# A change to a kernel

A Trainium2 kernel in raw Bass. Each change is traced through the code before it is run; then its result is given, and at the end why.

## The inputs

From the reference program:

~~~python
kernel_name = 'mk_macaron_d1_jaxref_r8_d56d55'
_drawn_inputs = setup_inputs
def setup_inputs(seed: int=0):
    np.random.seed(seed)
    _w = jnp.asarray
    def _L0_attn_setup():
        import jax, jax.numpy as jnp
        import numpy as np
        import math
        N_EMBD = 128
        N_HEAD = 16
        BLOCK_SIZE = 128
        B, T = (4, 128)
        key = jax.random.key(seed)
        ks = jax.random.split(key, 7)
        C = N_EMBD
        return {'x': jax.random.normal(ks[0], (B, T, C), dtype=jnp.float32), 'Wqk': jax.random.normal(ks[1], (C, 2 * C), dtype=jnp.float32) * 0.02, 'bqk': jnp.zeros((2 * C,), dtype=jnp.float32), 'Wgate': jax.random.normal(ks[2], (C, N_HEAD), dtype=jnp.float32) * 0.02, 'bgate': jnp.zeros((N_HEAD,), dtype=jnp.float32), 'Wproj': jax.random.normal(ks[3], (C, C), dtype=jnp.float32) * 0.02, 'bproj': jnp.zeros((C,), dtype=jnp.float32)}
    _L0_attn_in = _L0_attn_setup()
    def _L0_ffn_setup():
        import jax, jax.numpy as jnp
        import numpy as np
        B, T, D, E = (4, 128, 128, 8)
        HD = 4 * D
        key = jax.random.key(seed)
        k1, k2, k3, k4 = jax.random.split(key, 4)
        std = 0.5 * D ** (-0.5)
        bound = 3.0 ** 0.5 * std
        x = jax.random.normal(k1, (B, T, D), dtype=jnp.float32)
        router_w = jax.random.normal(k2, (E, D), dtype=jnp.float32) * 0.02
        expert_fc = jax.random.uniform(k3, (E, D, HD), dtype=jnp.float32, minval=-bound, maxval=bound)
        expert_proj = jax.random.normal(k4, (E, D, HD), dtype=jnp.float32) * 0.02
        return {'x': x, 'router_w': router_w, 'expert_fc': expert_fc, 'expert_proj': expert_proj}
    _L0_ffn_in = _L0_ffn_setup()
    _d = {'L0_attn_x': _L0_attn_in['x'], 'L0_attn_Wqk': _L0_attn_in['Wqk'], 'L0_attn_bqk': _L0_attn_in['bqk'], 'L0_attn_Wgate': _L0_attn_in['Wgate'], 'L0_attn_bgate': _L0_attn_in['bgate'], 'L0_attn_Wproj': _L0_attn_in['Wproj'], 'L0_attn_bproj': _L0_attn_in['bproj'], 'L0_ffn_router_w': _L0_ffn_in['router_w'], 'L0_ffn_expert_fc': _L0_ffn_in['expert_fc'], 'L0_ffn_expert_proj': _L0_ffn_in['expert_proj']}
    _x0 = _d['L0_attn_x']
    _d['L0_attn_x'] = jax.random.normal(jax.random.fold_in(jax.random.key(seed), 1), (8, 512, 128), dtype=_x0.dtype)
    del _x0
    return _d
def setup_inputs(seed=0):
    import zlib
    import numpy as np
    out = dict(_drawn_inputs(seed))
    spreads = {'L0_attn_bqk': (0.0, 0.8), 'L0_attn_bgate': (0.0, 0.8), 'L0_attn_bproj': (0.0, 0.1)}
    factors = {'L0_attn_Wqk': 8.0, 'L0_attn_Wgate': 8.0, 'L0_attn_Wproj': 8.0}
    for name, (base, spread) in spreads.items():
        noise = np.random.default_rng([zlib.crc32(name.encode()), seed]).standard_normal(out[name].shape)
        drawn = base * np.exp(spread * noise) if base else spread * noise
        out[name] = jnp.asarray(drawn.astype(out[name].dtype))
    for name, factor in factors.items():
        out[name] = (out[name] * factor).astype(out[name].dtype)
    return out
~~~

## The kernel

This version passes the check below. Parts that the changes do not touch are left out, as marked.

~~~python
import concourse.bass as bass
from concourse import mybir
from contextlib import ExitStack
B, T, C = 8, 512, 128
N_TILES = B * T // 128
N_HEADS, HEAD = 16, 8
WINDOWS = [max(4, 128 // 2 ** h) for h in range(N_HEADS)]
DENSE = 4
LIGHT = N_HEADS - DENSE
LC = LIGHT * HEAD
SHIFTS = 4
E, HID = 8, 512
KT = HID // 128
HALVES = 2
TH = N_TILES // HALVES
BH = B // HALVES
NBH = TH + E - 1
NB = HALVES * NBH
SCALE = HEAD ** -0.5
EPS = 1e-5
BIG = 1e30
NP = NB // 2
CROSS = NBH // 2
LQ, DK, LK, GL = 0, LC, LC + DENSE * HEAD, LC + C
QKG = LC + C + N_HEADS
UNITS = 7
GROUP = list(range(0, TH + 1, 2))
GROUPS, RG = len(GROUP) - 1, 2
FIRST = (slice(0, TH // 2), slice(TH // 2, TH))
OUT_BANK = (2, 6)
PAD = 8
PREV = [min(w, 128) for w in WINDOWS[:DENSE]]
SCORE_AT = []
for h in range(DENSE):
    SCORE_AT.append((h // 2, 0 if h % 2 == 0 else 128 + PREV[h - 1]))
BANK_COLS = [sum(128 + PREV[h] for h in (0, 1)), sum(128 + PREV[h] for h in (2, 3))]
CONST = {"ident": 128, "below": 128, "first_of_ties": E, "block_no": NBH, "full_blocks": TH,
# ... lines 38 to 42 left out
CONST_COLS = _at
SOON = CONST_AT["mask_first"][0]
def macaron(nc, x_in, w_qkg, b_qkg, w_q4, w_k4, b_q4, b_k4, w_proj, b_proj, w_router, w_fc, w_out, consts, out):
    f32, bf16, i32, u32 = mybir.dt.float32, mybir.dt.bfloat16, mybir.dt.int32, mybir.dt.uint32
    ALU, ACT, AX = mybir.AluOpType, mybir.ActivationFunctionType, mybir.AxisListType
    ds = bass.ds
    ctx = ExitStack()
    with ctx:
        def sb(name, shape, dt=f32):
            return ctx.enter_context(nc.sbuf_tensor(name, shape, dt))
        def sem(name):
            return ctx.enter_context(nc.semaphore(name))
        bank = [ctx.enter_context(nc.psum_tensor(f"bank{i}", [128, 512], f32)) for i in range(8)]
# ... lines 56 to 78 left out
        def const(name):
            a, b = CONST_AT[name]
            return cst[:, a:b]
# ... lines 82 to 88 left out
        before = sb("before", [128, E, TH])
# ... lines 90 to 127 left out
        P = sb("P", [128, 2, DENSE, 256])
        PT = sb("PT", [128, 2, DENSE, 2, 128])
# ... lines 130 to 139 left out
        rows_d = nc.dram_tensor("rows_d", [NB * 128, C], f32, kind="Internal")
        y_d = nc.dram_tensor("y_d", [NB * 128, C], f32, kind="Internal")
        k_d = nc.dram_tensor("k_d", [PAD + B * T, LC], f32, kind="Internal")
# ... lines 143 to 149 left out
        att_w_s = sem("attention_weights_loaded")
# ... lines 151 to 154 left out
        xres_s = sem("residual_updated")
        cent_s = sem("rows_centred")
        sq_s = sem("squares_ready")
        var_s = sem("squares_summed")
# ... lines 159 to 177 left out
        bias_s = sem("output_bias_added")
# ... lines 179 to 207 left out
        def span(h):
            return slice(h * TH, (h + 1) * TH)
        def probs_after(i, n):
            return 16 * i + 4 + 2 * n
        def batch(i):
            return slice(4 * i, 4 * i + 4)
        def len_of(tiles):
            return tiles.stop - tiles.start
        def runs(lo, hi, alone):
            cuts = sorted({lo, hi, *(c for a in alone for c in (a, a + 1) if lo <= c <= hi)})
            return list(zip(cuts, cuts[1:]))
        def ahead(i, n, k):
            i, n = i + (n + k) // UNITS, (n + k) % UNITS
            return (i, n) if i < B else None
        def unit(n):
            if n == 0:
                return 0, [(h, h * 128, 128) for h in range(DENSE)]
            t, k = (n + 1) // 2, (n - 1) % 2
            return t, [(h, SCORE_AT[h][1], 128 + PREV[h]) for h in (2 * k, 2 * k + 1)]
        block = ctx.enter_context(nc.Block())
        def normalise_batch(eng, i):
            eng.wait_ge(rstd_s, 6 if i >= BH else 4 + i // 2)
            if i:
                eng.wait_ge(a_px_s, i)
            eng.tensor_tensor(xb[:, :, :], xn[:, ds(i * 4, 4), :],
                              rstd[:, ds(i * 4, 4)].unsqueeze(2).to_broadcast([128, 4, C]), ALU.mult).then_inc(xb_s, 1)
        def light_products(eng, i, u):
            lq = qkg[:, u, :, LQ:LQ + LC]
            eng.wait_ge(ks_s[u], (i // 2 + 1) * 32 * SHIFTS)
            if i:
                eng.wait_ge(lsc_s, i)
            eng.tensor_tensor(prod4[:, :, :, :], ks4[:, u, :, :, :],
                              lq[:, :, 0:HEAD].unsqueeze(1).to_broadcast([128, SHIFTS, 4, HEAD]), ALU.mult)
            eng.tensor_tensor(prod[:, :, :, :], ks[:, u, :, :, :],
                              lq.unsqueeze(1).to_broadcast([128, SHIFTS, 4, LC]), ALU.mult).then_inc(lprod_s, 1)
        def light_parts(eng, i, u):
            eng.wait_ge(lp_s, i + 1)
            eng.tensor_tensor(part4[:, :, :, :].rearrange("p s t d -> p (s t) d"),
                              ks4[:, u, :, :, :].rearrange("p s t d -> p (s t) d"),
                              pl4[:, 0:SHIFTS, :, 0].rearrange("p s t -> p (s t)").unsqueeze(2).to_broadcast(
                                  [128, SHIFTS * 4, HEAD]), ALU.mult)
            eng.tensor_tensor(part[:, :, :, :].rearrange("p s t (h d) -> p (s t h) d", d=HEAD),
                              ks[:, u, :, :, :].rearrange("p s t (h d) -> p (s t h) d", d=HEAD),
                              pl4[:, SHIFTS:, :, :].rearrange("p s t h -> p (s t h)").unsqueeze(2).to_broadcast(
                                  [128, SHIFTS * 4 * LIGHT, HEAD]), ALU.mult).then_inc(lpart_s, 1)
        @block.sync
        def _(sp):
            for n, tiles in enumerate((*FIRST, span(1))):
                sp.dma_start(x[:, tiles, :], x_v[:, tiles, :]).then_inc(x_in_s[n], 16)
                if n == 0:
                    sp.dma_start(cst[:, 0:SOON], consts[:, 0:SOON]).then_inc(const_s, 16)
                    sp.dma_start(wr[:, :], w_router).then_inc(route_w_s, 16)
            sp.dma_start(cst[:, SOON:], consts[:, SOON:]).then_inc(late_const_s, 16)
            sp.wait_ge(cleared_s, 1)
            for h in range(HALVES):
                sp.dma_start(rows_d[h * NBH * 128:(h + 1) * NBH * 128, :].rearrange("(p n) c -> p n c", p=128),
                             yg[:, 0:NBH, :]).then_inc(zero_s, 16)
            sp.dma_start(k_d[0:PAD, :], yg[0:PAD, 0, 0:LC]).then_inc(zero_s, 16)
            sp.dma_start(fc[:, :, :], w_fc.rearrange("e d h -> d e h")).then_inc(ffn_w_s, 16)
            sp.dma_start(wo[:, :, :, :].rearrange("p e k d -> p (e k) d"),
                         w_out.rearrange("e (k p) d -> p (e k) d", p=128)).then_inc(ffn_w_s, 16)
            for dst, src in ((wqkg, w_qkg), (wq4, w_q4), (wk4, w_k4), (bq4, b_q4), (bk4, b_k4), (wproj, w_proj)):
                sp.dma_start(dst[:, :], src).then_inc(att_w_s, 16)
            sp.dma_start(bqkg[:, :], b_qkg.to_broadcast([128, QKG])).then_inc(att_w_s, 16)
            sp.dma_start(bproj[:, :], b_proj.to_broadcast([128, C])).then_inc(att_w_s, 16)
            def load(j):
                sp.dma_start(xs[:, :, :], rows_d[ds(j * 256, 256), :].rearrange("(u p) c -> p u c", p=128)
                             ).then_inc(ld_s, 16)
            def store(f, j, v):
                sp.wait_ge(y_s, 2 * j + (2 * NP * f + v + 1))
                sp.dma_start(y_d[ds(j * 256 + v * 128, 128), :], ys[:, v, :]).then_inc(st_s[v], 16)
            def ffn(f):
                scattered = 16 * TH * (f + 1)
                def step(j, first=False, last=False):
                    if not first:
                        store(f, j - 1, 1)
                    if not last:
                        sp.wait_ge(px_s, j + (NP * f + 2))
                        load(j + 2)
                    store(f, j, 0)
                sp.wait_ge(scat_s[0], scattered)
                load(0)
                sp.wait_ge(px_s, NP * f + 1)
                load(1)
                step(0, first=True)
                with sp.Fori(1, CROSS - 2) as j:
                    step(j)
                sp.wait_ge(scat_s[1], scattered)
                with sp.Fori(CROSS - 2, NP - 2) as j:
                    step(j)
                step(NP - 2, last=True)
                step(NP - 1, last=True)
                store(f, NP - 1, 1)
            def keys(i, u):
                sp.wait_ge(qkg_s, 2 * i + 2)
                sp.dma_start(k_d[ds(i * T + PAD, T), :].rearrange("(t p) c -> p t c", p=128),
                             qkg[:, u, :, LK:LK + LC]).then_inc(kw_s, 16)
                sp.wait_ge(kw_s, i * 16 + 16)
                for s in range(SHIFTS):
                    sp.dma_start(ks[:, u, s, :, :],
                                 k_d[ds(i * T + (PAD + s + 1 - SHIFTS), T), :].rearrange("(t p) c -> p t c", p=128)
                                 ).then_inc(ks_s[u], 16)
                for s in range(SHIFTS):
                    sp.dma_start(ks4[:, u, s, :, :],
                                 k_d[ds(i * T + (PAD + s + 1 - 2 * SHIFTS), T), 0:HEAD].rearrange(
                                     "(t p) c -> p t c", p=128)).then_inc(ks_s[u], 16)
            ffn(0)
            sp.wait_ge(zero_s, 48)
            for i in range(B):
                keys(i, i % 2)
            ffn(1)
            sp.wait_ge(xres_s, 5)
            sp.dma_start(out_v[:, span(0), :], x[:, span(0), :]).then_inc(out_s, 16)
            for i in range(BH, B):
                sp.wait_ge(xres_s, i - BH + 6)
                sp.dma_start(out_v[:, 4 * i:4 * i + 4, :], x[:, 4 * i:4 * i + 4, :]).then_inc(out_s, 16)
            sp.wait_ge(out_s, 16 * (1 + BH))
        @block.gpsimd
        def _(pool):
            pool.memset(yg[:, 0:NBH, :], 0.0).then_inc(cleared_s, 1)
            pool.memset(ones[:, :], 1.0).then_inc(cleared_s, 1)
            pool.memset(P[:, :, :, :], 0.0).then_inc(cleared_s, 1)
            pool.memset(sc[:, :, :, :], -BIG).then_inc(cleared_s, 1)
            def scatter(f, h):
                pool.wait_ge(slot_s, HALVES * f + h + 1)
                for t in range(h * TH, (h + 1) * TH):
                    pool.indirect_dma_start(
                        out=rows_d[:, :], out_offset=bass.IndirectOffsetOnAxis(ap=slot[:, t:t + 1].bitcast(u32), axis=0),
                        in_=xn[:, t, :], in_offset=None).then_inc(scat_s[h], 16)
            def gather(f, h):
                for v in range(2):
                    pool.wait_ge(st_s[v], 16 * (NP * f + (CROSS + 1 if h == 0 else NP)))
                for t in range(h * TH, (h + 1) * TH):
                    pool.indirect_dma_start(
                        out=yg[:, t, :], out_offset=None, in_=y_d[0:(h + 1) * NBH * 128, :],
                        in_offset=bass.IndirectOffsetOnAxis(ap=slot[:, t:t + 1].bitcast(u32), axis=0)
                    ).then_inc(gath_s[t // 4], 16)
            def squares(n, tiles):
                pool.wait_ge(cent_s, n + 1)
                pool.wait_ge(var_s, n)
                pool.tensor_tensor(sq[:, 0:len_of(tiles), :], xn[:, tiles, :], xn[:, tiles, :], ALU.mult).then_inc(sq_s, 1)
            def add_output_bias(h):
                pool.wait_ge(att_w_s, 16 * 8)
                pool.tensor_tensor(x[:, span(h), :], x[:, span(h), :],
                                   bproj[:, :].unsqueeze(1).to_broadcast([128, TH, C]), ALU.add).then_inc(bias_s, 1)
            def window(i):
                if i > 0:
                    light_products(pool, i, i % 2)
                if i + 2 < B:
                    normalise_batch(pool, i + 2)
                if i == 1:
                    squares(5, span(1))
                if i + 1 < B:
                    light_parts(pool, i, i % 2)
                if i == 1:
                    add_output_bias(1)
            pool.wait_ge(zero_s, 48)
            scatter(0, 0)
            scatter(0, 1)
            gather(0, 0)
            squares(3, FIRST[0])
            normalise_batch(pool, 0)
            gather(0, 1)
            squares(4, FIRST[1])
            add_output_bias(0)
            for i in range(B):
                window(i)
            scatter(1, 0)
            scatter(1, 1)
            gather(1, 0)
            gather(1, 1)
        @block.scalar
        def _(act):
            act.preload_act_table(ACT.Exp)
            def squares(n, tiles):
                act.wait_ge(cent_s, n + 1)
                if n:
                    act.wait_ge(var_s, n)
                act.activation(sq[:, 0:tiles.stop - tiles.start, :], xn[:, tiles, :], ACT.Square).then_inc(sq_s, 1)
            def route_copy(f, h, g, banks):
                m = (HALVES * f + h) * GROUPS + g
                w = 128 * (GROUP[g + 1] - GROUP[g])
                act.wait_ge(rt_px_s, m + 1)
                if m >= 2:
                    act.wait_ge(logit_s, m - 1)
                act.activation(rT[:, m % 2, 0:w], bank[banks[g % 2]][:, 0:w], ACT.Copy).then_inc(rt_T_s, 1)
            def copy_rows(f, j, v):
                if v == 0:
                    act.wait_ge(px_s, j + (NP * f + 1))
                act.activation(xT[:, v, :], bank[5][:, v * 128:(v + 1) * 128], ACT.Copy).then_inc(xT_s, 1)
            its_expert = [act.alloc_register(f"expert_of_block{v}") for v in range(2)]
            def load_expert(j, v):
                act.reg_load(its_expert[v], expert[0:1, ds(2 * j + v, 1)])
            def copy_weights(v):
                e = act.snap(its_expert[v], min_val=0, max_val=E - 1)
                act.activation(fcb[:, v, :], fc[:, ds(e, 1), :].rearrange("p e h -> p (e h)"), ACT.Copy)
            def squares_of(f, j, v):
                act.wait_ge(r_s, 2 * j + (2 * NP * f + v + 1))
                block_h = hT[:, v, :, :].rearrange("p k c -> p (k c)")
                act.activation(block_h, block_h, ACT.Square).then_inc(hT_s, 1)
            def ffn_step(f, j, left=2):
                if left == 0:
                    squares_of(f, j, 0)
                    squares_of(f, j, 1)
                    return
                act.wait_ge(h_s, 2 * j + (2 * NP * f + 1))
                copy_weights(0)
                squares_of(f, j, 0)
                load_expert(j + 1, 1)
                copy_rows(f, j + 1, 0)
                act.wait_ge(h_s, 2 * j + (2 * NP * f + 2))
                copy_weights(1)
                copy_rows(f, j + 1, 1)
                if left > 1:
                    load_expert(j + 2, 0)
                squares_of(f, j, 1)
            def ffn(f, work):
                for v in range(2):
                    load_expert(0, v)
                    copy_weights(v)
                    copy_rows(f, 0, v)
                load_expert(1, 0)
                for lo, hi in runs(0, NP - 2, work):
                    if hi > lo + 1:
                        with act.Fori(lo, hi) as j:
                            ffn_step(f, j)
                    else:
                        ffn_step(f, lo)
                ffn_step(f, NP - 2, left=1)
                for w in work.get(NP - 1, ()):
                    w()
                ffn_step(f, NP - 1, left=0)
            def copy_batch(i):
                act.wait_ge(a_px_s, i + 1)
                act.activation(xnT[:, i % 2, :], bank[6][:, :], ACT.Copy).then_inc(a_xT_s, 1)
            def copy_queries(i, heads):
                act.wait_ge(q_s, i + 1)
                for h in heads:
                    act.activation(qT[:, i % 2, h, :], bank[7][:, :], ACT.Identity, bias=bq4s[:, h:h + 1],
                                   scale=const("head_scale")[:, h:h + 1]).then_inc(qkT_s, 1)
            def copy_keys(i):
                act.wait_ge(k_s, i + 1)
                act.activation(kT[:, i % 2, :], bank[6][:, :], ACT.Identity, bias=bk4[:, 0:1]).then_inc(qkT_s, 1)
            def dense_probs(i, n):
                act.wait_ge(nmax_s, UNITS * i + n + 1)
                if n == 1 and i:
                    act.wait_ge(pt_s, UNITS * i)
                t, heads = unit(n)
                for h, a0, w in heads:
                    act.activation(P[:, t % 2, h, 256 - w:256], bank[(n + i) % 2][:, a0:a0 + w], ACT.Exp,
                                   bias=nmax[:, t, h:h + 1], accum_out=den[:, i % 2, t, h:h + 1]).then_inc(p_s, 1)
            def copy_probs(i, n):
                t = (n + 1) // 2
                act.wait_ge(pt_s, UNITS * i + n + 1)
                if 4 * i + t > 1:
                    act.wait_ge(pv_s, 4 * i + t - 1)
                if n == 0:
                    act.activation(PT[:, 0, :, 1, :], bank[3][:, :].rearrange("p (h q) -> p h q", h=DENSE),
                                   ACT.Copy).then_inc(ptc_s, 1)
                else:
                    k = (n - 1) % 2
                    act.activation(PT[:, t % 2, 2 * k:2 * k + 2, :, :].rearrange("p h a q -> p (h a q)"),
                                   bank[3][:, :], ACT.Copy).then_inc(ptc_s, 1)
            def light_probs(i):
                act.wait_ge(lsc_s, i + 1)
                act.activation(pl[:, :], scm[:, :], ACT.Exp, scale=SCALE).then_inc(lp_s, 1)
            def gates(i):
                act.wait_ge(gl_s, i + 1)
                act.activation(ge[:, i % 2, :, :], gl[:, :, :], ACT.Exp).then_inc(ge_s, 1)
            def copy_gated(i):
                act.wait_ge(gp_s, i + 1)
                act.activation(gT, bank[6][:, :], ACT.Copy).then_inc(gT_s, 1)
            def slot_of(i, n):
                nxt = ahead(i, n, 1)
                if nxt:
                    dense_probs(*nxt)
                copy_probs(i, n)
                if i + 1 < B:
                    if n == 0:
                        copy_batch(i + 1)
                    if n in (1, 2):
                        copy_queries(i + 1, (2 * n - 2, 2 * n - 1))
                    if n == 3:
                        copy_keys(i + 1)
                    if n == 6:
                        gates(i + 1)
                if n == (5 if i + 1 < B else 4):
                    light_probs(i)
                if n == 4 and i:
                    copy_gated(i - 1)
                if i >= 2 and n == 1:
                    squares(6 + i - 2, batch(i - 2))
                if i >= 3 and n < 2:
                    route_copy(1, (i - 3) // BH, (i - 3) % BH * 2 + n, (2, 2))
            squares(0, FIRST[0])
            squares(1, FIRST[1])
            for g in range(GROUPS):
                route_copy(0, 0, g, (6, 7))
            squares(2, span(1))
            for g in range(GROUPS):
                route_copy(0, 1, g, (6, 7))
            act.wait_ge(late_const_s, 16)
            act.activation(identb[:, :], ident, ACT.Copy).then_inc(masks_s, 1)
            a, b_ = CONST_AT["mask_first"][0], CONST_AT["mask_rest"][1]
            act.activation(maskb[:, :], cst[:, a:b_], ACT.Copy).then_inc(masks_s, 1)
            act.wait_ge(slot_s, 2)
            act.wait_ge(ffn_w_s, 32)
            act.wait_ge(att_w_s, 16 * 8)
            act.activation(bq4s[:, :], bq4[:, :], ACT.Copy, scale=SCALE).then_inc(bq_s, 1)
            ffn(0, {})
            copy_batch(0)
            act.wait_ge(bq_s, 1)
            copy_queries(0, range(DENSE))
            copy_keys(0)
            gates(0)
            dense_probs(0, 0)
            for i in range(B):
                for n in range(UNITS):
                    slot_of(i, n)
            for g in (2, 3):
                route_copy(1, 1, g, (2, 2))
            copy_gated(B - 1)
            squares(12, batch(B - 2))
            for g in (4, 5):
                route_copy(1, 1, g, (2, 2))
            squares(13, batch(B - 1))
            for g in (6, 7):
                route_copy(1, 1, g, (2, 2))
            ffn(1, {})
        @block.vector
        def _(dve):
            steps = [0]
            def step(ins):
                steps[0] += 1
                ins.then_inc(step_s, 1)
                dve.wait_ge(step_s, steps[0])
            def row_sums(tiles):
                step(nc.vector.tensor_reduce(rowsum[:, tiles], x[:, tiles, :], AX.X, ALU.add))
            def over_c(a, tiles):
                return a[:, tiles].unsqueeze(2).to_broadcast([128, tiles.stop - tiles.start, C])
            def centre(tiles, more=False):
                ins = nc.vector.scalar_tensor_tensor(xn[:, tiles, :], over_c(rowsum, tiles), -1.0 / C,
                                                     x[:, tiles, :], ALU.mult, ALU.add)
                if not more:
                    ins.then_inc(cent_s, 1)
            def sum_squares(n, tiles, at, more=False):
                dve.wait_ge(sq_s, n + 1)
                ins = nc.vector.tensor_reduce(var[:, tiles], sq[:, at:at + len_of(tiles), :], AX.X, ALU.add)
                if not more:
                    ins.then_inc(var_s, 1)
            def variance(n, tiles):
                sum_squares(n, tiles, 0)
            def root_guess(n, tiles):
                dve.wait_ge(var_s, n + 1)
                step(nc.vector.tensor_scalar(var[:, tiles], var[:, tiles], 1.0 / C, EPS, ALU.mult, ALU.add))
                step(nc.vector.tensor_scalar(rstd[:, tiles].bitcast(i32), var[:, tiles].bitcast(i32),
                                             -0.5, float(0x5f3759df), ALU.mult, ALU.add))
            def root_step(tiles, last=False):
                near = newton[:, 0:len_of(tiles)]
                step(nc.vector.tensor_tensor(near, rstd[:, tiles], rstd[:, tiles], ALU.mult))
                step(nc.vector.scalar_tensor_tensor(near, near, -0.5, var[:, tiles], ALU.mult, ALU.mult))
                root = nc.vector.scalar_tensor_tensor(rstd[:, tiles], near, 1.5, rstd[:, tiles], ALU.add, ALU.mult)
                if last:
                    root.then_inc(rstd_s, 1)
                else:
                    step(root)
            def spread(n, tiles):
                root_guess(n, tiles)
                for k in range(3):
                    root_step(tiles, last=k == 2)
            def normalise(n, tiles):
                dve.wait_ge(rstd_s, n + 1)
                nc.vector.tensor_tensor(xn[:, tiles, :], xn[:, tiles, :], over_c(rstd, tiles), ALU.mult).then_inc(norm_s, 1)
            def choose(f, h, b):
                n = HALVES * f + h
                logits = bank[b][:, 384:384 + TH * E].rearrange("p (t e) -> p t e", e=E)
                def along(ap):
                    return ap.unsqueeze(2).to_broadcast([128, TH, E])
                dve.wait_ge(logit_s, GROUPS * (n + 1))
                step(nc.vector.tensor_reduce(top[:, :], logits, AX.X, ALU.max))
                step(nc.vector.tensor_tensor(tied[:, :, :], logits, along(top[:, :]), ALU.is_equal))
                step(nc.vector.tensor_tensor(tied[:, :, :], tied[:, :, :],
                                             const("first_of_ties").unsqueeze(1).to_broadcast([128, TH, E]), ALU.mult))
                step(nc.vector.tensor_reduce(top2[:, :], tied[:, :, :], AX.X, ALU.max))
                nc.vector.tensor_tensor(hot[:, :, :], tied[:, :, :], along(top2[:, :]),
                                        ALU.is_equal).then_inc(hot_s, 1)
            def count_blocks(f, h, b):
                counts = bank[b][:, 128:128 + TH * E].rearrange("p (t e) -> p e t", e=E)
                flat = lambda a: a[:, :, :].rearrange("p e t -> p (e t)")
                dve.wait_ge(rank_s, HALVES * f + h + 1)
                step(nc.vector.tensor_copy(cnt[:, :, :], counts))
                step(nc.vector.tensor_tensor_scan(flat(upto), ones[:, :], flat(cnt), 0.0, ALU.mult, ALU.add))
                step(nc.vector.tensor_tensor(before[:, :, :], upto[:, :, :], cnt[:, :, :], ALU.subtract))
                step(nc.vector.tensor_tensor(n_tok[:, :], upto[:, :, TH - 1], before[:, :, 0], ALU.subtract))
                step(nc.vector.tensor_tensor(over[:, :, :], n_tok[:, :].unsqueeze(2).to_broadcast([128, E, TH]),
                                             const("full_blocks").unsqueeze(1).to_broadcast([128, E, TH]), ALU.is_gt))
                step(nc.vector.tensor_reduce(n_blk[:, :], over[:, :, :], AX.X, ALU.add))
                step(nc.vector.tensor_tensor_scan(blk_end[:, :], ones[:, 0:E], n_blk[:, :], 0.0, ALU.mult, ALU.add))
            def place_blocks(f, h):
                step(nc.vector.tensor_tensor(base[:, :], blk_end[:, :], n_blk[:, :], ALU.subtract))
                step(nc.vector.scalar_tensor_tensor(base[:, :], base[:, :], 128.0, before[:, :, 0],
                                                    ALU.mult, ALU.subtract))
                step(nc.vector.tensor_tensor(past[:, :, :], const("block_no")[0:1, :].unsqueeze(2).to_broadcast([1, NBH, E]),
                                             blk_end[0:1, :].unsqueeze(1).to_broadcast([1, NBH, E]), ALU.is_ge))
                step(nc.vector.tensor_reduce(expert_f[:, :], past[:, :, :], AX.X, ALU.add))
                step(nc.vector.tensor_scalar(expert[:, h * NBH:(h + 1) * NBH], expert_f[:, :], float(E - 1), None, ALU.min))
            def place_tokens(f, h, b):
                ranks = bank[b][:, 0:TH * E].rearrange("p (t e) -> p t e", e=E)
                step(nc.vector.tensor_tensor(place[:, :, :], before[:, :, :],
                                             base[:, :].unsqueeze(2).to_broadcast([128, E, TH]), ALU.add))
                step(nc.vector.tensor_tensor(slot_e[:, :, :], place[:, :, :].rearrange("p e t -> p t e"), ranks, ALU.add))
                step(nc.vector.tensor_tensor(slot_e[:, :, :], slot_e[:, :, :], hot[:, :, :], ALU.mult))
                step(nc.vector.tensor_reduce(slot_f[:, :], slot_e[:, :, :], AX.X, ALU.add))
                nc.vector.tensor_scalar(slot[:, span(h)], slot_f[:, :], float(h * NBH * 128), None,
                                        ALU.add).then_inc(slot_s, 1)
            def relu(f, j, v):
                dve.wait_ge(h_s, 2 * j + (2 * NP * f + v + 1))
                nc.vector.tensor_scalar(hT[:, v, :, :].rearrange("p k c -> p (k c)"), bank[v][:, :], 0.0, None,
                                        ALU.max).then_inc(r_s, 1)
            def copy_out(f, j, v, fresh=False):
                dve.wait_ge(py_s, 2 * j + (2 * NP * f + v + 1))
                if not fresh:
                    dve.wait_ge(st_s[v], (j + NP * f) * 16)
                nc.vector.tensor_copy(ys[:, v, :], bank[OUT_BANK[f] + v][:, 0:128]).then_inc(y_s, 1)
            def ffn_step(f, j, first=False, second=False, between=()):
                relu(f, j, 0)
                if not first:
                    copy_out(f, j - 1, 1, fresh=second and f == 0)
                for w in between:
                    w()
                relu(f, j, 1)
                copy_out(f, j, 0, fresh=first and f == 0)
            def ffn(f, work):
                for lo, hi in runs(0, NP, {0, 1, *work}):
                    if hi > lo + 1:
                        with dve.Fori(lo, hi) as j:
                            ffn_step(f, j)
                    else:
                        between, after = work.get(lo, ((), ()))
                        ffn_step(f, lo, lo == 0, lo == 1, between)
                        for w in after:
                            w()
                copy_out(f, NP - 1, 1)
            def residual(f, tiles, n):
                for g in range(tiles.start // 4, tiles.stop // 4):
                    dve.wait_ge(gath_s[g], 64 * (f + 1))
                nc.vector.scalar_tensor_tensor(x[:, tiles, :], yg[:, tiles, :], 0.5, x[:, tiles, :],
                                               ALU.mult, ALU.add).then_inc(xres_s, 1)
                dve.wait_ge(xres_s, n)
            def add_bias(i, k):
                dve.wait_ge(qkg_p_s, 2 * i + k + 1)
                nc.vector.tensor_tensor(qkg[:, i % 2, 2 * k:2 * k + 2, :],
                                        bank[5][:, 0:2 * QKG].rearrange("p (t c) -> p t c", t=2),
                                        bqkg[:, :].unsqueeze(1).to_broadcast([128, 2, QKG]), ALU.add).then_inc(qkg_s, 1)
            def dense_max(i, n):
                dve.wait_ge(s_s, UNITS * i + n + 1)
                t, heads = unit(n)
                s = bank[(n + i) % 2]
                if n == 0:
                    mx = nc.vector.tensor_reduce(nmax[:, 0, :], s[:, :].rearrange("p (h k) -> p h k", h=DENSE),
                                                 AX.X, ALU.max, negate=True)
                else:
                    for h, a0, w in heads:
                        mx = nc.vector.tensor_reduce(nmax[:, t, h:h + 1], s[:, a0:a0 + w], AX.X, ALU.max, negate=True)
                mx.then_inc(nmax_s, 1)
            def light_sums(i):
                dve.wait_ge(lprod_s, i + 1)
                nc.vector.tensor_reduce(sc[:, 0:SHIFTS, :, 0].rearrange("p s t -> p (s t)"),
                                        prod4[:, :, :, :].rearrange("p s t d -> p (s t) d"), AX.X, ALU.add)
                step(nc.vector.tensor_reduce(sc[:, SHIFTS:, :, :].rearrange("p s t h -> p (s t) h"),
                                             prod[:, :, :, :].rearrange("p s t (h d) -> p (s t) h d", d=HEAD),
                                             AX.X, ALU.add))
                step(nc.vector.tensor_tensor(sc[:, :, 0, :], sc[:, :, 0, :],
                                             const("light_mask").rearrange("p (s h) -> p s h", s=8), ALU.add))
            def light_scores(i):
                scm_s = scm[:, :].rearrange("p (s a) -> p s a", s=8)
                sc_s = sc[:, :, :, :].rearrange("p s t h -> p s (t h)")
                step(nc.vector.tensor_reduce(lmax[:, :], sc_s.rearrange("p s a -> p a s"), AX.X, ALU.max))
                nc.vector.tensor_tensor(scm_s, sc_s, lmax[:, :].unsqueeze(1).to_broadcast([128, 8, 4 * LIGHT]),
                                        ALU.subtract).then_inc(lsc_s, 1)
            def gate_logits(i):
                g = qkg[:, i % 2, :, GL:]
                dve.wait_ge(qkg_s, 2 * i + 2)
                if i:
                    dve.wait_ge(ge_s, i)
                step(nc.vector.tensor_reduce(gmax[:, :], g, AX.X, ALU.max))
                nc.vector.tensor_tensor(gl[:, :, :], g, gmax[:, :].unsqueeze(2).to_broadcast([128, 4, N_HEADS]),
                                        ALU.subtract).then_inc(gl_s, 1)
            def over_d(a):
                return a.unsqueeze(a.ndim).to_broadcast(list(a.shape) + [HEAD])
            def light_outputs(i):
                dve.wait_ge(lpart_s, i + 1)
                nc.vector.tensor_reduce(o4[:, :], part4[:, :, :, :].rearrange("p s t d -> p (t d) s"), AX.X, ALU.add)
                nc.vector.tensor_reduce(den[:, i % 2, :, DENSE:], pl4.rearrange("p s t h -> p t h s"), AX.X, ALU.add)
                step(nc.vector.tensor_reduce(osh[:, :, :].rearrange("p t c -> p (t c)"),
                                             part[:, :, :, :].rearrange("p s t c -> p (t c) s"), AX.X, ALU.add))
                step(nc.vector.tensor_tensor(osh[:, :, 0:HEAD], osh[:, :, 0:HEAD],
                                             o4[:, :].rearrange("p (t d) -> p t d", d=HEAD), ALU.add))
            def gate(i):
                u = i % 2
                dve.wait_ge(ge_s, i + 1)
                step(nc.vector.tensor_reduce(gsum[:, :], ge[:, u, :, :], AX.X, ALU.add))
                dve.wait_ge(p_s, probs_after(i, UNITS - 1))
                step(nc.vector.tensor_tensor(dg[:, :, :], den[:, u, :, :],
                                             gsum[:, :].unsqueeze(2).to_broadcast([128, 4, N_HEADS]), ALU.mult))
                step(nc.vector.reciprocal(rc[:, :, :], dg[:, :, :]))
                step(nc.vector.tensor_tensor(fac[:, :, :], ge[:, u, :, :], rc[:, :, :], ALU.mult))
                if i:
                    dve.wait_ge(gp_s, i)
                nc.vector.tensor_tensor(gated[:, :, DENSE * HEAD:].rearrange("p t (h d) -> p t h d", d=HEAD),
                                        osh[:, :, :].rearrange("p t (h d) -> p t h d", d=HEAD),
                                        over_d(fac[:, :, DENSE:]), ALU.mult)
                dve.wait_ge(pv_s, 4 * i + 4)
                nc.vector.tensor_tensor(gated[:, :, 0:DENSE * HEAD].rearrange("p t (h d) -> p t h d", d=HEAD),
                                        bank[4][:, 0:4 * DENSE * HEAD].rearrange("p (t h d) -> p t h d", t=4, d=HEAD),
                                        over_d(fac[:, :, 0:DENSE]), ALU.mult).then_inc(gated_s, 1)
            def attended(i):
                dve.wait_ge(proj_s, i + 1)
                dve.wait_ge(bias_s, i // BH + 1)
                nc.vector.tensor_tensor(x[:, ds(i * 4, 4), :], bank[7][:, :].rearrange("p (t c) -> p t c", t=4),
                                        x[:, ds(i * 4, 4), :], ALU.add).then_inc(att_s, 1)
            def half_attended(i):
                dve.wait_ge(att_s, i)
            besides = {
                (0, 2): lambda: light_products(nc.vector, 0, 0),
                (0, 5): lambda: residual(0, span(1), 4),
                (0, 6): lambda: row_sums(span(1)), (1, 0): lambda: centre(span(1)),
                (0, 3): lambda: variance(4, FIRST[1]), (0, 4): lambda: spread(4, FIRST[1]),
                (1, 3): lambda: variance(5, span(1)), (1, 5): lambda: spread(5, span(1)),
                (BH + 2, 3): lambda: choose(1, 0, 2),
                (BH + 2, 5): lambda: (count_blocks(1, 0, 2), place_blocks(1, 0)),
                (BH + 2, 6): lambda: place_tokens(1, 0, 2),
                (BH + 3, 5): lambda: (light_parts(nc.vector, B - 1, (B - 1) % 2), light_outputs(B - 1)),
            }
            def slot_of(i, n):
                nxt = ahead(i, n, 2)
                if nxt:
                    dense_max(*nxt)
                if i:
                    if n == 0:
                        light_outputs(i - 1)
                    if n == 1:
                        gate(i - 1)
                    if n == 6:
                        attended(i - 1)
                early = i + 1 == B
                if n == 3 - early:
                    light_sums(i)
                if i + 1 < B:
                    if n in (2, 4):
                        add_bias(i + 1, n // 2 - 1)
                    if n == 5:
                        gate_logits(i + 1)
                if n == 4 - early:
                    light_scores(i)
                if i >= 2:
                    if n == 0:
                        half_attended(i - 1)
                        row_sums(batch(i - 2))
                        centre(batch(i - 2))
                    if n == 2:
                        variance(6 + i - 2, batch(i - 2))
                    if n == 5:
                        spread(6 + i - 2, batch(i - 2))
                    if n == 6:
                        normalise(6 + i - 2, batch(i - 2))
                if (i, n) in besides:
                    besides[i, n]()
            dve.wait_ge(const_s, 16)
            dve.wait_ge(cleared_s, 4)
            dve.wait_ge(x_in_s[0], 16)
            row_sums(FIRST[0])
            centre(FIRST[0])
            dve.wait_ge(x_in_s[1], 16)
            row_sums(FIRST[1])
            variance(0, FIRST[0])
            centre(FIRST[1])
            spread(0, FIRST[0])
            normalise(0, FIRST[0])
            variance(1, FIRST[1])
            spread(1, FIRST[1])
            normalise(1, FIRST[1])
            dve.wait_ge(x_in_s[2], 16)
            row_sums(span(1))
            choose(0, 0, 4)
            centre(span(1))
            count_blocks(0, 0, 4)
            place_blocks(0, 0)
            place_tokens(0, 0, 4)
            variance(2, span(1))
            spread(2, span(1))
            normalise(2, span(1))
            choose(0, 1, 3)
            count_blocks(0, 1, 3)
            place_blocks(0, 1)
            place_tokens(0, 1, 3)
            first, second = batch(0), batch(1)
            ffn(0, {NP - 6: ([lambda: residual(0, first, 1)], [lambda: residual(0, second, 2)]),
                    NP - 5: ([lambda: row_sums(first)], [lambda: row_sums(second)]),
                    NP - 4: ([lambda: centre(first, more=True)], [lambda: centre(second)]),
                    NP - 3: ((), [lambda: sum_squares(3, first, 0, more=True)]),
                    NP - 2: ([lambda: sum_squares(3, second, 4)], [lambda: root_guess(3, FIRST[0])]),
                    NP - 1: ([lambda: root_step(FIRST[0])],
                             [lambda: root_step(FIRST[0]), lambda: root_step(FIRST[0], last=True)])})
            residual(0, FIRST[1], 3)
            row_sums(FIRST[1])
            centre(FIRST[1])
            dve.wait_ge(att_w_s, 16 * 8)
            dve.wait_ge(late_const_s, 16)
            add_bias(0, 0)
            normalise_batch(nc.vector, 1)
            add_bias(0, 1)
            gate_logits(0)
            dense_max(0, 0)
            dense_max(0, 1)
            for i in range(B):
                for n in range(UNITS):
                    slot_of(i, n)
            gate(B - 1)
            def normalise_last(i):
                half_attended(i + 1)
                row_sums(batch(i))
                centre(batch(i))
                variance(6 + i, batch(i))
                spread(6 + i, batch(i))
                normalise(6 + i, batch(i))
            normalise_last(B - 2)
            attended(B - 1)
            normalise_last(B - 1)
            choose(1, 1, 2)
            ffn(1, {0: ((), [lambda: count_blocks(1, 1, 2)]),
                    1: ([lambda: place_blocks(1, 1)], [lambda: place_tokens(1, 1, 2)]),
                    NP - 5: ((), [lambda: residual(1, span(0), 5)])})
            for i in range(BH, B):
                residual(1, batch(i), i - BH + 6)
        @block.tensor
        def _(pe):
            def route_turn(f, h, g, banks):
                m = (HALVES * f + h) * GROUPS + g
                pe.wait_ge(norm_s, 4 + (h * TH + GROUP[g]) // 4 if f else (3 if h else 1 + GROUP[g] // len_of(FIRST[0])))
                if (f, h, g) == (1, 1, 0):
                    pe.wait_ge(slot_s, 3)
                if m > 1:
                    pe.wait_ge(rt_T_s, m - (banks[0] != banks[1]))
                for k, t in enumerate(range(GROUP[g], GROUP[g + 1])):
                    mm = pe.transpose(bank[banks[g % 2]][:, k * 128:(k + 1) * 128], xn[:, h * TH + t, :], ident)
                mm.then_inc(rt_px_s, 1)
            def route_logits(f, h, g, b):
                m = (HALVES * f + h) * GROUPS + g
                pe.wait_ge(rt_T_s, m + 1)
                for k, t in enumerate(range(GROUP[g], GROUP[g + 1])):
                    mm = pe.matmul(bank[b][:, 384 + t * E:384 + t * E + E], rT[:, m % 2, k * 128:(k + 1) * 128], wr[:, :],
                                   start=True, stop=True)
                mm.then_inc(logit_s, 1)
            def route(f, h, groups, b):
                route_turn(f, h, groups[0], (6, 7))
                for g in groups:
                    if g + 1 in groups:
                        route_turn(f, h, g + 1, (6, 7))
                    route_logits(f, h, g, b)
            def rank(f, h, b):
                pe.wait_ge(hot_s, HALVES * f + h + 1)
                choice = hot[:, :, :].rearrange("p t e -> p (t e)")
                pe.matmul(bank[b][:, 0:128], const("below"), choice, start=True, stop=True)
                pe.matmul(bank[b][:, 128:256], ones[:, :], choice, start=True, stop=True).then_inc(rank_s, 1)
            def turn_rows(f, j):
                pe.wait_ge(ld_s, (j + (NP * f + 1)) * 16)
                for v in range(2):
                    mm = pe.transpose(bank[5][:, v * 128:(v + 1) * 128], xs[:, v, :], ident)
                mm.then_inc(px_s, 1)
            def first_products(f, j, v, first=False):
                if v == 0 or first:
                    pe.wait_ge(xT_s, 2 * j + (2 * NP * f + v + 1))
                for k in range(KT):
                    mm = pe.matmul(bank[v][:, k * 128:(k + 1) * 128], fcb[:, v, k * 128:(k + 1) * 128], xT[:, v, :],
                                   start=True, stop=True)
                mm.then_inc(h_s, 1)
            def second_products(f, j, v):
                e = pe.value_load(expert[0:1, ds(2 * j + v, 1)], min_val=0, max_val=E - 1)
                pe.wait_ge(hT_s, 2 * j + (2 * NP * f + v + 1))
                for k in range(KT):
                    mm = pe.matmul(bank[OUT_BANK[f] + v][:, 0:128], hT[:, v, k, :], wo[:, ds(e, 1), k, :],
                                   start=(k == 0), stop=(k == KT - 1))
                mm.then_inc(py_s, 1)
            def ffn_step(f, j, first=False, last=False):
                first_products(f, j, 0)
                if first:
                    pe.wait_ge(xT_s, 2 * NP * f + 2)
                else:
                    second_products(f, j - 1, 1)
                if not last:
                    turn_rows(f, j + 1)
                first_products(f, j, 1, first)
                second_products(f, j, 0)
# ... lines 902 to 917 left out
            def turn_batch(i):
                pe.wait_ge(xb_s, i + 1)
                if i >= 3:
                    pe.wait_ge(gT_s, i - 2)
                for t in range(4):
                    mm = pe.transpose(bank[6][:, t * 128:(t + 1) * 128], xb[:, t, :], ident)
                mm.then_inc(a_px_s, 1)
            def dense_queries(i):
                pe.wait_ge(a_xT_s, i + 1)
                if i >= 3:
                    pe.wait_ge(att_s, i - 2)
                pe.matmul(bank[7][:, :], wq4[:, :], xnT[:, i % 2, :], start=True, stop=True).then_inc(q_s, 1)
            def dense_keys(i):
                pe.matmul(bank[6][:, :], wk4[:, :], xnT[:, i % 2, :], start=True, stop=True).then_inc(k_s, 1)
            def project_tiles(i, k):
                if 2 * i + k:
                    pe.wait_ge(qkg_s, 2 * i + k)
                for v in range(2):
                    t = 2 * k + v
                    mm = pe.matmul(bank[5][:, v * QKG:(v + 1) * QKG], xnT[:, i % 2, t * 128:(t + 1) * 128], wqkg[:, :],
                                   start=True, stop=True)
                mm.then_inc(qkg_p_s, 1)
# ... lines 940 to 954 left out
            def turn_probs(i, n):
                pe.wait_ge(p_s, probs_after(i, n))
                if UNITS * i + n:
                    pe.wait_ge(ptc_s, UNITS * i + n)
                t, heads = unit(n)
                for c in range(4):
                    if n == 0:
                        src = P[:, 0, c, 128:256]
                    else:
                        src = P[:, t % 2, heads[c // 2][0], 128 * (c % 2):128 * (c % 2) + 128]
                    mm = pe.transpose(bank[3][:, c * 128:(c + 1) * 128], src, ident)
                mm.then_inc(pt_s, 1)
# ... lines 967 to 980 left out
            def turn_gated(i):
                pe.wait_ge(gated_s, i + 1)
                pe.wait_ge(qkT_s, (DENSE + 1) * min(i + 3, B))
                for t in range(4):
                    mm = pe.transpose(bank[6][:, t * 128:(t + 1) * 128], gated[:, t, :], ident)
                mm.then_inc(gp_s, 1)
            def project(i):
                pe.wait_ge(gT_s, i + 1)
                for t in range(4):
                    mm = pe.matmul(bank[7][:, t * 128:(t + 1) * 128], gT[:, t * 128:(t + 1) * 128], wproj[:, :],
                                   start=True, stop=True)
                mm.then_inc(proj_s, 1)
# ... lines 993 to 1047 left out
            def route_batch(g):
                for k in (g, g + 1):
                    route_turn(1, 1, k, (2, 2))
                    route_logits(1, 1, k, 2)
# ... lines 1052 to 1060 left out
def kernel(**inputs):
# ... lines 1062 to 1067 left out
    def spread_heads(w):
        z = np.zeros((w.shape[0], 32 - HEAD), w.dtype)
        return np.concatenate([p for h in range(DENSE) for p in (w[:, h * HEAD:(h + 1) * HEAD], z)], axis=1)
# ... lines 1071 to 1076 left out
    consts = {
# ... lines 1078 to 1081 left out
        "first_of_ties": np.tile(np.arange(E, 0, -1), (128, 1)),
        "block_no": np.tile(np.arange(NBH), (128, 1)),
        "full_blocks": np.tile(128 * np.arange(TH), (128, 1)),
# ... lines 1085 to 1103 left out
    args = [nc.dram_tensor(f"in_{n}", v.shape, mb.dt.from_np(v.dtype), kind="ExternalInput").ap() for n, v in arrays.items()]
    out = nc.dram_tensor("out_rows", (B, T, C), mb.dt.float32, kind="ExternalOutput").ap()
# ... lines 1106 to 1109 left out
~~~

## The check

Each version is built for the chip and then run in the instruction-level simulator with its race detector on. The run must end, and the outputs must be finite and agree with the reference within bounds. A version can fail by a data race, a semaphore race, a deadlock, NaN or inf, wrong values, a read of memory that it has not written, or a refusal by the build. The simulator fills memory that was never written with NaN and refuses most reads of bytes that still belong to an earlier tile.

## Change 1, to the kernel above

~~~diff
--- before.py
+++ after.py
@@ -348,6 +348,7 @@
                 pool.tensor_tensor(sq[:, 0:len_of(tiles), :], xn[:, tiles, :], xn[:, tiles, :], ALU.mult).then_inc(sq_s, 1)
             def add_output_bias(h):
                 pool.wait_ge(att_w_s, 16 * 8)
+                pool.wait_ge(cent_s, 5 + h)
                 pool.tensor_tensor(x[:, span(h), :], x[:, span(h), :],
                                    bproj[:, :].unsqueeze(1).to_broadcast([128, TH, C]), ALU.add).then_inc(bias_s, 1)
             def window(i):
@@ -368,7 +369,6 @@
             squares(3, FIRST[0])
             normalise_batch(pool, 0)
             gather(0, 1)
-            squares(4, FIRST[1])
             add_output_bias(0)
             for i in range(B):
                 window(i)
@@ -519,6 +519,7 @@
             act.wait_ge(bq_s, 1)
             copy_queries(0, range(DENSE))
             copy_keys(0)
+            squares(4, FIRST[1])
             gates(0)
             dense_probs(0, 0)
             for i in range(B):
@@ -732,7 +733,7 @@
                 (0, 2): lambda: light_products(nc.vector, 0, 0),
                 (0, 5): lambda: residual(0, span(1), 4),
                 (0, 6): lambda: row_sums(span(1)), (1, 0): lambda: centre(span(1)),
-                (0, 3): lambda: variance(4, FIRST[1]), (0, 4): lambda: spread(4, FIRST[1]),
+                (0, 0): lambda: variance(4, FIRST[1]), (0, 1): lambda: spread(4, FIRST[1]),
                 (1, 3): lambda: variance(5, span(1)), (1, 5): lambda: spread(5, span(1)),
                 (BH + 2, 3): lambda: choose(1, 0, 2),
                 (BH + 2, 5): lambda: (count_blocks(1, 0, 2), place_blocks(1, 0)),
~~~

### Trace

1. The diff, hunk by hunk.
 - `add_output_bias(h)`: new wait `cent_s >= 5 + h` before the in-place add on `x[:, span(h), :]`.
 - Pool loses `squares(4, FIRST[1])` between `gather(0, 1)` and `add_output_bias(0)`; it read `xn` tiles 8..15, wrote `sq[:, 0:8]` and raised `sq_s`.
 - ACT gains `squares(4, FIRST[1])` after `copy_keys(0)`, with the same buffers and `sq_s`.
 - DVE: `variance(4)` moves from slot (0,3) to (0,0), and `spread(4)` from (0,4) to (0,1). Touched: `sq`, `var`, `rstd`, `newton`, `var_s`, `rstd_s`.

2. Counts of `cent_s`. `centre` raises it for FIRST[0] (1), FIRST[1] (2), span(1) (3) and, inside ffn(0), `second` (4); `first` has `more=True`. After ffn(0), `centre(FIRST[1])` gives 5; (1,0) gives 6; batch(0) at i=2 gives 7. TH=16, so FIRST[1] is tiles 8..15.

3. Does the bias add still follow all readers of the old `x`? The removed squares carried `cent_s >= 5` on Pool's path. The new wait for h=0 is exactly 5. On DVE, `residual(0, FIRST[1], 3)` waits for its own completion, `row_sums` goes through `step`, and `centre` carries the fifth increment, so every printed write and read of tiles 0..15 is complete. For h=1 the value is 6, raised by `centre(span(1))` after residual and row_sums at (0,5) and (0,6). Pool's `squares(5)` already needed 6 at that place, so no new block arises. `attended(i)` still waits `bias_s >= i // BH + 1`. Ordered.

4. Did the removed `var_s >= 4` wait protect anything else on Pool? It guarded `sq`, which Pool next writes in `squares(5)` under `var_s >= 5`. The next `normalise_batch(pool, 2)` waits `rstd_s >= 5` and `a_px_s >= 2`, so its `xn` and `rstd` inputs have their own order.

5. ACT's new write of `sq`. Its helper waits `cent_s >= 5` and `var_s >= 4`. The fourth `var_s` comes from `sum_squares(3, second, 4)`, which first waited `sq_s >= 4`, the Pool write. The read of `sq[:, 0:4]` stands earlier on DVE: is it covered by this increment? It was issued at NP-3, and later work passed explicit `step_s` completion waits (`root_guess`, `root_step`, `row_sums`) before `cent_s` reached 5. ScalarE and VectorE queues are strict FIFO in the Trainium skill's PSUM page. Both reads are finished.

6. `sq_s` has two incrementing engines; can they mix? ACT gives 1..3, Pool 4, ACT 5, Pool 6, ACT 7 onwards. ACT's fifth needs `var_s >= 4`, hence `sq_s >= 4` already seen. Pool's sixth needs `var_s >= 5`, raised only by variance(4) after its wait for 5. ACT's seventh needs `var_s >= 6`. Each threshold has one possible increment.

7. Deadlock? ACT reaches the new squares after `copy_keys(0)`. It waits for DVE's `centre(FIRST[1])`, placed before `add_bias(0, 0)`; DVE needs `gath_s[2..3] >= 64` there, from Pool's `gather(0, 0)`, and ffn(0)'s last products, for which ACT has finished its ffn. Nothing there needs `gates(0)` or `dense_probs(0, 0)`. DVE then passes dense_max(0,0), (0,1), and at slot (0,0) dense_max(0,2), before waiting `sq_s >= 5`. ACT's squares precede all slot work and wait for no result of that slot. Score lines are partly left out, but bank 0's reuse can only need `dense_probs(0, 0)`, which ACT reaches after squares and gates; `gate_logits(0)` precedes slot (0,0). No cycle.

8. Earlier spread. At (0,1) `root_guess` waits `var_s >= 5`, satisfied by (0,0). It writes `var` and `rstd` columns 8..15. Pool's `normalise_batch(0)` reads columns 0..3, DVE's batch 1 reads 4..7; batch 2 waits for 5. The middle case, batch 4, needs 6 and still gets it from (1,5). The last, batch 7, also needs 6. The dictionary keys (0,0) and (0,1) were free.

9. Could `sq` share bytes with another buffer (declarations left out)? The new write has the old one's semaphore bounds, and its reader finishes at (0,0) instead of (0,3). No printed line shows an alias; unseen declarations are not guessed at.

10. `xn` tiles 8..15: ACT reads them after the centre; DVE rewrites tiles 8..11 first at i=4, long after waiting `sq_s >= 5`. ACT Square on SBUF fp32 is legal and already used with a shape of eight tiles. ScalarE's page puts cheap functions in every table set; if a reload is needed, the build inserts it.

11. Forecast: the riskiest new access is Pool's `x` update without the squares before it, closed by `pool.wait_ge(cent_s, 5 + h)`. The cross-engine `sq` write is closed by `act.wait_ge(var_s, n)`. No fault was found, so a pass is expected.

Verdict before the run: it passes the check (chance of passing: 93 in 100).

### Result

The version passed the check.

## Why change 1 passed

A near version failed with a data race:

~~~text
RaceCondition: Single-core race (core 0)
READ(x) without proper synchronization with prior op WRITE(x) which is DVE instruction #201, but this READ is only synchronized with DVE instructions through #200.
Prior Instruction I-2066 : DVE TensorScalarPtr wait:S[outputs_gathered3]>=64 out=[dt.float32@x_set+1024:[[4096, 128], [1, 1024]]] in=[dt.float32@yg_set+1024:[[4096, 128], [1, 1024]], 0.5, dt.float32@x_set+1024:[[4096, 128], [1, 1024]]] op0=AluOpType.mult reverse0=False op1=AluOpType.add reverse1=False apply_transpose=False is_tensor_scalar_addr=False is_scalar_tensor_tensor=True is_tensor_tensor_scan=False negate_second_output=False  update:S[residual_updated]++1
[cut]
~~~

From that version to this one:

~~~diff
--- before.py
+++ after.py
@@ -349,4 +349,5 @@
             def add_output_bias(h):
                 pool.wait_ge(att_w_s, 16 * 8)
+                pool.wait_ge(cent_s, 5 + h)
                 pool.tensor_tensor(x[:, span(h), :], x[:, span(h), :],
                                    bproj[:, :].unsqueeze(1).to_broadcast([128, TH, C]), ALU.add).then_inc(bias_s, 1)
~~~

The easiest place to break was `add_output_bias(0)` on Pool. It rewrites `x[:, span(0), :]`, tiles 0 to 15, in place. In the kernel before the change, `squares(4, FIRST[1])` stood just ahead of it on Pool and waited `cent_s >= 5`. That increment comes from `centre(FIRST[1])`, which follows `residual(0, FIRST[1], 3)` and `row_sums(FIRST[1])` on DVE. Moving the squares to ACT takes that wait away, and `pool.wait_ge(cent_s, 5 + h)` puts it back.

The near version lacks only this line. Its message names DVE #201, which writes `x_set+1024` for 1024 elements after waiting `outputs_gathered3 >= 64`. At 128 columns a tile this is tiles 8 to 15, so it is `residual(0, FIRST[1], 3)`. The unnamed reader is likely the Pool bias add. Pool was ordered through #200, likely the `copy_out(f, NP - 1, 1)` just before the residual, because `gather(0, 1)` waits on stores that wait `y_s`.

The rule, from the message, is that a read on another engine needs a semaphore path from the prior write.

The moved squares hold too: `act.wait_ge(var_s, n)` guards `sq`, and DVE waits `sq_s >= 5` at (0, 0).

On a chip. No chip run of this version is shown, and a pass in the simulator leaves that open.

The trace in hindsight. The forecast was right. Step 3 decided it, by tying `cent_s` value 5 to the end of the residual, row sums and centring of tiles 8 to 15. Recounted: `cent_s` reaches 5 after ffn(0) and 6 at (1, 0); the `sq_s` values run ACT 1 to 3, Pool 4, ACT 5, Pool 6, ACT 7; `normalise_batch(pool, 2)` waits `rstd_s >= 5` and `a_px_s >= 2`.

Steps 7 and 9 rested partly on left-out lines, the scores code and the buffer declarations. The pass settles for the checker that no deadlock arises and that no race on `sq` is reported.

To carry over. When an instruction moves to another engine, list the waits that leave its old queue with it, and check that each later access on that queue is still ordered after the last producer of those bytes and, if it writes them, after their earlier readers too.
